# A change to a kernel

A Trainium2 kernel in raw Bass. Each change is traced through the code before it is run; then its result is given, and at the end why.

## The inputs

The reference program's inputs, by name, type and shape:

~~~text
dense_ctx: float32 [1024, 16]
ids: int32 [1024, 32]
tbl_0: float32 [125000, 64]
tbl_1: float32 [1000, 64]
tbl_2: float32 [125000, 64]
tbl_3: float32 [12500, 64]
tbl_4: float32 [125000, 64]
tbl_5: float32 [12500, 64]
tbl_6: float32 [1250, 64]
tbl_7: float32 [1000, 64]
tbl_8: float32 [12500, 64]
tbl_9: float32 [1000, 64]
tbl_10: float32 [12500, 64]
tbl_11: float32 [1000, 64]
tbl_12: float32 [12500, 64]
tbl_13: float32 [1250, 64]
tbl_14: float32 [1250, 64]
tbl_15: float32 [12500, 64]
tbl_16: float32 [12500, 64]
tbl_17: float32 [1000, 64]
tbl_18: float32 [12500, 64]
tbl_19: float32 [1250, 64]
tbl_20: float32 [1250, 64]
tbl_21: float32 [1000, 64]
tbl_22: float32 [1250, 64]
tbl_23: float32 [1250, 64]
tbl_24: float32 [1250, 64]
tbl_25: float32 [1250, 64]
tbl_26: float32 [1000, 64]
tbl_27: float32 [1000, 64]
tbl_28: float32 [1000, 64]
tbl_29: float32 [1000, 64]
tbl_30: float32 [1000, 64]
tbl_31: float32 [1000, 64]
W_top1: float32 [512, 512]
b_top1: float32 [512]
W_top2: float32 [512, 256]
b_top2: float32 [256]
W_top3: float32 [256, 1]
L0_rec_W: float32 [496, 64, 64]
~~~

## The kernel

This version passes the check below.

~~~python
import concourse.bass as bass
from concourse import mybir
from contextlib import ExitStack
FP32 = mybir.dt.float32
INT32 = mybir.dt.int32
ALU = mybir.AluOpType
ACT = mybir.ActivationFunctionType
BATCH, FIELDS, DIM, DENSE = 1024, 32, 64, 16
PAIRS = FIELDS * (FIELDS - 1) // 2
HID1, HID2 = 512, 256
PART = 128
HALF = 512
HALVES = BATCH // HALF
TILES = HALF // PART
LEVELS = FIELDS // 2
KT = 4
STEPS = [(m, mp) for m in reversed(range(LEVELS)) for mp in range(m, LEVELS)]
NS = len(STEPS)
COL = {step: PART * n for n, step in enumerate(STEPS)}
BLOCKS = []
for n, (m, mp) in enumerate(STEPS):
    BLOCKS += [(n, 0)] if mp == m else [(n, 0), (n, 1)]
GROUP = 4
GROUPS = len(BLOCKS) // GROUP
GROUPS_PER_KT = GROUPS // KT
LAG = 2
LRING, PRING, XRING = 3, 5, 4
LAST_BLOCK_OF_STEP = {s: b for b, (s, _) in enumerate(BLOCKS)}
def pair_row(i, j):
    return i * (2 * FIELDS - i - 1) // 2 + j - i - 1
def groups_after(s):
    done = s - LAG
    return [g for g in range(GROUPS) if BLOCKS[GROUP * g + GROUP - 1][0] == done]
def groups_left():
    return [g for g in range(GROUPS) if BLOCKS[GROUP * g + GROUP - 1][0] > NS - 1 - LAG]
def transposes_after(m, mp):
    return mp == max(m, LEVELS - 2)
def place(block):
    g = block // GROUP
    return g // GROUPS_PER_KT, 32 * (block % GROUP) + 2 * (g % GROUPS_PER_KT)
def top1_runs():
    runs = {}
    singles = []
    for b, (s, side) in enumerate(BLOCKS):
        m, mp = STEPS[s]
        kt, part = place(b)
        if m == mp:
            singles.append((kt, part + 1, pair_row(2 * m, 2 * m + 1), 0))
            continue
        runs.setdefault((2 * m + side, kt, b % GROUP), []).append((part, pair_row(2 * m + side, 2 * mp)))
    out = []
    for (_, kt, _), rows in runs.items():
        at = 0
        for n in range(1, len(rows) + 1):
            if n == len(rows) or rows[n][0] != rows[n - 1][0] + 2 or rows[n][1] != rows[n - 1][1] + 4:
                out.append((kt, *rows[at], n - at))
                at = n
    return out + singles
def build(nc, dense_ctx, ids, tables, W_top1, b_top1, W_top2, b_top2, W_top3, W, y):
    ctx = ExitStack()
    with ctx:
        def sb(name, shape, dt=FP32):
            return ctx.enter_context(nc.sbuf_tensor(name, shape, dt))
        def sem(name):
            return ctx.enter_context(nc.semaphore(name))
        ids_sb = sb("ids_sb", [PART, BATCH // PART, FIELDS], INT32)
        dense_sb = sb("dense_sb", [PART, BATCH // PART, DENSE])
        rows = sb("rows", [PART, XRING, TILES, 2 * DIM])
        xT = sb("xT", [PART, HALVES, LEVELS, HALF])
        Wsb = sb("Wsb", [PART, NS * PART])
        prod = sb("prod", [PART, PRING, 2, HALF])
        w1 = sb("w1", [PART, KT, HID1])
        w1d = sb("w1d", [DENSE, HID1])
        w2 = sb("w2", [PART, HID1 // PART, HID2])
        w3 = sb("w3", [PART, HID2 // PART])
        b1 = sb("b1", [PART, HID1 // PART])
        b2 = sb("b2", [PART, HID2 // PART])
        zT = sb("zT", [PART, KT, HALF])
        denseT = sb("denseT", [DENSE, HALVES, HALF])
        h1T = sb("h1T", [PART, HID1 // PART, HALF])
        h2T = sb("h2T", [PART, HID2 // PART, HALF])
        ysb = sb("ysb", [1, HALVES, HALF])
        ident = sb("ident", [PART, PART])
        pick = sb("pick", [PART, 62])
        left = ctx.enter_context(nc.psum_tensor("left", [PART, LRING, 2, HALF], FP32))
        zacc = ctx.enter_context(nc.psum_tensor("zacc", [PART, HALF], FP32))
        xps = ctx.enter_context(nc.psum_tensor("xps", [PART, HALF], FP32))
        ids_in = sem("ids_in")
        dense_in = sem("dense_in")
        consts_in = sem("consts_in")
        w1_in = sem("w1_in")
        w1_zeroed = sem("w1_zeroed")
        w_zeroed = sem("w_zeroed")
        w_in = [sem(f"w_in{m}") for m in range(LEVELS)]
        rows_in = [sem(f"rows_in{r}") for r in range(XRING)]
        ident_zeroed = sem("ident_zeroed")
        ident_made = sem("ident_made")
        pick_zeroed = sem("pick_zeroed")
        pick_made = sem("pick_made")
        x_transposed = sem("x_transposed")
        x_ready = sem("x_ready")
        dense_transposed = sem("dense_transposed")
        dense_ready = sem("dense_ready")
        left_ready = sem("left_ready")
        prod_ready = sem("prod_ready")
        groups_summed = sem("groups_summed")
        z_ready = sem("z_ready")
        h1_summed = sem("h1_summed")
        h1_ready = sem("h1_ready")
        h2_summed = sem("h2_summed")
        h2_ready = sem("h2_ready")
        y_summed = sem("y_summed")
        y_ready = sem("y_ready")
        y_out = sem("y_out")
        runs = top1_runs()
        block = ctx.enter_context(nc.Block())
        @block.sync
        def _(sp):
            sp.dma_start(ids_sb[:, :, :], ids.rearrange("(t p) f -> p t f", p=PART)).then_inc(ids_in, 16)
            sp.dma_start(dense_sb[:, :, :], dense_ctx.rearrange("(t p) k -> p t k", p=PART)).then_inc(dense_in, 16)
            for m in reversed(range(LEVELS)):
                col = COL[(m, m)]
                for side in range(2):
                    i = 2 * m + side
                    n = FIELDS - 1 - i
                    if n == 0:
                        continue
                    at = col + (DIM if side == 0 else PART)
                    sp.dma_start(
                        Wsb[DIM * side:DIM * side + DIM, at:at + n * DIM].rearrange("d (p e) -> d p e", e=DIM),
                        W[pair_row(i, i + 1):pair_row(i, i + 1) + n, :, :].rearrange("p d e -> d p e"),
                    ).then_inc(w_in[m], 16)
            sp.wait_ge(w1_zeroed, 1)
            for kt, part, row, n in runs:
                if n == 0:
                    dst, src = w1[part:part + 1, kt, :], W_top1[row:row + 1, :]
                    sp.dma_start(dst, src).then_inc(w1_in, 16)
                else:
                    for two in range(2):
                        src = W_top1[row + two:row + two + 4 * (n - 1) + 1:4, :]
                        dst = w1[part + two:part + two + 2 * (n - 1) + 1:2, kt, :]
                        sp.dma_start(dst, src).then_inc(w1_in, 16)
            sp.dma_start(w1d[:, :], W_top1[PAIRS:PAIRS + DENSE, :]).then_inc(consts_in, 16)
            sp.dma_start(w2[:, :, :], W_top2.rearrange("(k p) n -> p k n", p=PART)).then_inc(consts_in, 16)
            sp.dma_start(w3[:, :], W_top3.rearrange("(k p) n -> p (k n)", p=PART),
                         allow_slow_non_contiguous=True).then_inc(consts_in, 16)
            sp.dma_start(b1[:, :], b_top1.rearrange("(k p) -> p k", p=PART),
                         allow_slow_non_contiguous=True).then_inc(consts_in, 16)
            sp.dma_start(b2[:, :], b_top2.rearrange("(k p) -> p k", p=PART),
                         allow_slow_non_contiguous=True).then_inc(consts_in, 16)
            for h in range(HALVES):
                sp.wait_ge(y_ready, h + 1)
                sp.dma_start(y[HALF * h:HALF * h + HALF, :].rearrange("b n -> n b"), ysb[0:1, h, :]).then_inc(y_out, 16)
            sp.wait_ge(y_out, 16 * HALVES)
        @block.gpsimd
        def _(pool):
            nc.gpsimd.memset(ident[:, :], 0.0).then_inc(ident_zeroed, 1)
            pool.wait_ge(ident_zeroed, 1)
            nc.gpsimd.affine_select(out=ident[:, :], in_=ident[:, :], compare_op=ALU.not_equal, fill=1.0,
                                    base=0, pattern=[[-1, PART]], channel_multiplier=1).then_inc(ident_made, 1)
            pool.wait_ge(ids_in, 16)
            for h in range(HALVES):
                for m in reversed(range(LEVELS)):
                    n = LEVELS * h + LEVELS - 1 - m
                    if n >= XRING:
                        pool.wait_ge(x_transposed, n - XRING + 1)
                    for t in range(TILES):
                        for side in range(2):
                            f = 2 * m + side
                            nc.gpsimd.indirect_dma_start(
                                rows[:, n % XRING, t, DIM * side:DIM * side + DIM], None, tables[f][:, :],
                                bass.IndirectOffsetOnAxis(ap=ids_sb[:, TILES * h + t, f:f + 1], axis=0),
                            ).then_inc(rows_in[n % XRING], 16)
        @block.tensor
        def _(pe):
            def transpose_level(n):
                pe.wait_ge(rows_in[n % XRING], 16 * 2 * TILES * (n // XRING + 1))
                if n == 0:
                    pe.wait_ge(ident_made, 1)
                    pe.wait_ge(dense_ready, HALVES)
                else:
                    pe.wait_ge(x_ready, n)
                for t in range(TILES):
                    last = nc.tensor.transpose(xps[:, PART * t:PART * t + PART], rows[:, n % XRING, t, :], ident[:, :])
                last.then_inc(x_transposed, 1)
            def sum_group(h, g):
                part, k = g // GROUPS_PER_KT, g % GROUPS_PER_KT
                pe.wait_ge(prod_ready, NS * h + BLOCKS[GROUP * g + GROUP - 1][0] + 1)
                if k == 0 and KT * h + part > 0:
                    pe.wait_ge(z_ready, KT * h + part)
                for q in range(GROUP):
                    s, side = BLOCKS[GROUP * g + q]
                    last = nc.tensor.matmul(zacc[32 * q:32 * q + 32, :], pick[:, 30 - 2 * k:62 - 2 * k],
                                            prod[:, (NS * h + s) % PRING, side, :],
                                            start=(k == 0), stop=(k == GROUPS_PER_KT - 1), skip_group_check=True)
                last.then_inc(groups_summed, 1)
            pe.wait_ge(ident_made, 1)
            pe.wait_ge(dense_in, 16)
            for h in range(HALVES):
                if h:
                    pe.wait_ge(dense_ready, h)
                for t in range(TILES):
                    last = nc.tensor.transpose(xps[0:DENSE, PART * t:PART * t + PART],
                                               dense_sb[:, TILES * h + t, :], ident[:, :])
                last.then_inc(dense_transposed, 1)
            transpose_level(0)
            pe.wait_ge(w_zeroed, 1)
            pe.wait_ge(pick_made, 2)
            for h in range(HALVES):
                for s, (m, mp) in enumerate(STEPS):
                    at = NS * h + s
                    if mp == m:
                        pe.wait_ge(x_ready, LEVELS * h + LEVELS - m)
                        if h == 0:
                            pe.wait_ge(w_in[m], 16 if m == LEVELS - 1 else 32)
                    if at >= LRING:
                        pe.wait_ge(prod_ready, at - LRING + 1)
                    if h and s < LRING:
                        pe.wait_ge(h2_ready, 2 * h)
                        pe.wait_ge(y_ready, h)
                    col = COL[(m, mp)]
                    for side in range(1 if mp == m else 2):
                        half = slice(DIM * side, DIM * side + DIM)
                        last = nc.tensor.matmul(left[:, at % LRING, side, :], Wsb[half, col:col + PART],
                                                xT[half, h, m, :], start=True, stop=True)
                    last.then_inc(left_ready, 1)
                    if transposes_after(m, mp) and LEVELS * h + LEVELS - m < LEVELS * HALVES:
                        transpose_level(LEVELS * h + LEVELS - m)
                    for g in groups_after(s):
                        sum_group(h, g)
                for g in groups_left():
                    sum_group(h, g)
                pe.wait_ge(prod_ready, NS * (h + 1))
                pe.wait_ge(z_ready, KT * (h + 1))
                if h == 0:
                    pe.wait_ge(w1_in, 16 * sum(2 if n else 1 for *_, n in runs))
                    pe.wait_ge(consts_in, 16 * 5)
                for o in range(HID1 // PART):
                    cols = slice(PART * o, PART * o + PART)
                    for k in range(KT):
                        nc.tensor.matmul(left[:, o // 2, o % 2, :], w1[:, k, cols], zT[:, k, :],
                                         start=(k == 0), stop=False)
                    nc.tensor.matmul(left[:, o // 2, o % 2, :], w1d[:, cols], denseT[:, h, :],
                                     start=False, stop=True).then_inc(h1_summed, 1)
                for o in range(HID2 // PART):
                    for k in range(HID1 // PART):
                        if o == 0:
                            pe.wait_ge(h1_ready, HID1 // PART * h + k + 1)
                        last = nc.tensor.matmul(left[:, 2, o, :], w2[:, k, PART * o:PART * o + PART], h1T[:, k, :],
                                                start=(k == 0), stop=(k == HID1 // PART - 1))
                    last.then_inc(h2_summed, 1)
                for k in range(HID2 // PART):
                    pe.wait_ge(h2_ready, HID2 // PART * h + k + 1)
                    last = nc.tensor.matmul(left[0:1, 0, 0, :], w3[:, k:k + 1], h2T[:, k, :],
                                            start=(k == 0), stop=(k == HID2 // PART - 1))
                last.then_inc(y_summed, 1)
        @block.vector
        def _(dve):
            nc.vector.memset(pick[:, :], 0.0).then_inc(pick_zeroed, 1)
            for m in range(LEVELS):
                last = nc.vector.memset(Wsb[0:DIM, COL[(m, m)]:COL[(m, m)] + DIM], 0.0)
            last.then_inc(w_zeroed, 1)
            nc.vector.memset(w1[:, :, :], 0.0).then_inc(w1_zeroed, 1)
            dve.wait_ge(pick_zeroed, 1)
            nc.vector.memset(pick[0:DIM, 30:31], 1.0).then_inc(pick_made, 1)
            nc.vector.memset(pick[DIM:PART, 31:32], 1.0).then_inc(pick_made, 1)
            for h in range(HALVES):
                for s, (m, mp) in enumerate(STEPS):
                    at = NS * h + s
                    dve.wait_ge(left_ready, at + 1)
                    if at >= PRING:
                        old = at - PRING
                        g = LAST_BLOCK_OF_STEP[old % NS] // GROUP
                        dve.wait_ge(groups_summed, GROUPS * (old // NS) + g + 1)
                    sides = 1 if mp == m else 2
                    xj = xT[:, h, mp, :].unsqueeze(1).broadcast_to([PART, sides, HALF])
                    nc.vector.tensor_tensor(prod[:, at % PRING, 0:sides, :], left[:, at % LRING, 0:sides, :],
                                            xj, ALU.mult).then_inc(prod_ready, 1)
        @block.scalar
        def _(act):
            for h in range(HALVES):
                act.wait_ge(dense_transposed, h + 1)
                nc.scalar.copy(denseT[:, h, :], xps[0:DENSE, :]).then_inc(dense_ready, 1)
            def copy_level(n):
                act.wait_ge(x_transposed, n + 1)
                nc.scalar.copy(xT[:, n // LEVELS, LEVELS - 1 - n % LEVELS, :], xps[:, :]).then_inc(x_ready, 1)
            def copy_part(h, g):
                if g % GROUPS_PER_KT == GROUPS_PER_KT - 1:
                    part = g // GROUPS_PER_KT
                    act.wait_ge(groups_summed, GROUPS * h + g + 1)
                    if h:
                        act.wait_ge(h1_summed, HID1 // PART * h)
                    nc.scalar.copy(zT[:, part, :], zacc[:, :]).then_inc(z_ready, 1)
            copy_level(0)
            for h in range(HALVES):
                for s, (m, mp) in enumerate(STEPS):
                    if transposes_after(m, mp) and LEVELS * h + LEVELS - m < LEVELS * HALVES:
                        copy_level(LEVELS * h + LEVELS - m)
                    for g in groups_after(s):
                        copy_part(h, g)
                for g in groups_left():
                    copy_part(h, g)
                act.wait_ge(consts_in, 16 * 5)
                for o in range(HID1 // PART):
                    act.wait_ge(h1_summed, HID1 // PART * h + o + 1)
                    if h:
                        act.wait_ge(h2_summed, HID2 // PART * h)
                    nc.scalar.activation(h1T[:, o, :], left[:, o // 2, o % 2, :], ACT.Relu,
                                         bias=b1[:, o:o + 1]).then_inc(h1_ready, 1)
                for o in range(HID2 // PART):
                    act.wait_ge(h2_summed, HID2 // PART * h + o + 1)
                    if h:
                        act.wait_ge(y_summed, h)
                    nc.scalar.activation(h2T[:, o, :], left[:, 2, o, :], ACT.Relu,
                                         bias=b2[:, o:o + 1]).then_inc(h2_ready, 1)
                act.wait_ge(y_summed, h + 1)
                nc.scalar.copy(ysb[0:1, h, :], left[0:1, 0, 0, :]).then_inc(y_ready, 1)
TABLES = [f"tbl_{f}" for f in range(FIELDS)]
INPUTS = ["dense_ctx", "ids", *TABLES, "W_top1", "b_top1", "W_top2", "b_top2", "W_top3", "L0_rec_W"]
def kernel(**inputs):
    import numpy as np
    import concourse.bacc as bacc
    from concourse.bass_utils import run_bass_kernel_spmd
    nc = bacc.Bacc("TRN2", target_bir_lowering=False, num_devices=1)
    arrays, aps = {}, {}
    for name in INPUTS:
        a = np.ascontiguousarray(inputs[name])
        arrays[f"in_{name}"] = a
        aps[name] = nc.dram_tensor(f"in_{name}", a.shape, mybir.dt.from_np(a.dtype), kind="ExternalInput").ap()
    y = nc.dram_tensor("out_y", (BATCH, 1), FP32, kind="ExternalOutput").ap()
    build(nc, aps["dense_ctx"], aps["ids"], [aps[t] for t in TABLES], aps["W_top1"], aps["b_top1"],
          aps["W_top2"], aps["b_top2"], aps["W_top3"], aps["L0_rec_W"], y)
    r = run_bass_kernel_spmd(nc, [arrays], core_ids=[0])
    return r.results[0]["out_y"]
~~~

## The check

Each version is built for the chip and then run in the instruction-level simulator with its race detector on. The run must end, and the outputs must be finite and agree with the reference within bounds. A version can fail by a data race, a semaphore race, a deadlock, NaN or inf, wrong values, a read of memory that it has not written, or a refusal by the build. The simulator fills memory that was never written with NaN and refuses most reads of bytes that still belong to an earlier tile. The race detector takes semaphore waits and drains, with what follows from them, as order. Queue order serves between TensorE's matmuls and transposes, except in the row-tile case below; on another engine it does not order a compute instruction's write after an earlier compute instruction's read, whatever the distance. It also counts as data races, when nothing orders them, two engines on one PSUM bank and 32-partition quadrant, reads included; two matmuls from different row tiles of one tiling mode into one bank and quadrant; and two Pool instructions in which different Q7 cores both read or both write the same 16 partitions, the cores being counted from each operand's start partition. A wait on an engine's compute instruction covers its earlier compute instructions. Most reads of SBUF or PSUM bytes last written under another tensor's name are refused, padding included.

## Change 1, to the kernel above

~~~diff
--- before.py
+++ after.py
@@ -5,57 +5,64 @@
 INT32 = mybir.dt.int32
 ALU = mybir.AluOpType
 ACT = mybir.ActivationFunctionType
+FP32R = mybir.dt.float32r
 BATCH, FIELDS, DIM, DENSE = 1024, 32, 64, 16
 PAIRS = FIELDS * (FIELDS - 1) // 2
 HID1, HID2 = 512, 256
 PART = 128
 HALF = 512
 HALVES = BATCH // HALF
-TILES = HALF // PART
+TILES = BATCH // PART
 LEVELS = FIELDS // 2
 KT = 4
-STEPS = [(m, mp) for m in reversed(range(LEVELS)) for mp in range(m, LEVELS)]
-NS = len(STEPS)
-COL = {step: PART * n for n, step in enumerate(STEPS)}
-BLOCKS = []
-for n, (m, mp) in enumerate(STEPS):
-    BLOCKS += [(n, 0)] if mp == m else [(n, 0), (n, 1)]
+O1, O2 = HID1 // PART, HID2 // PART
+TURNS = [[(i, m) for m in range((i + 1) // 2, LEVELS)] for i in reversed(range(FIELDS))]
+FIRST = [sum(len(t) for t in TURNS[:n]) for n in range(FIELDS + 1)]
+BLOCKS = [b for t in TURNS for b in t]
+NB = len(BLOCKS)
 GROUP = 4
-GROUPS = len(BLOCKS) // GROUP
+GROUPS = NB // GROUP
 GROUPS_PER_KT = GROUPS // KT
+CHUNK = 4
 LAG = 2
-LRING, PRING, XRING = 3, 5, 4
-LAST_BLOCK_OF_STEP = {s: b for b, (s, _) in enumerate(BLOCKS)}
+AHEAD = 4
+LRING, PRING, ROWRING, XRING, RAWRING = 3, 5, 6, 3, 3
 def pair_row(i, j):
     return i * (2 * FIELDS - i - 1) // 2 + j - i - 1
-def groups_after(s):
-    done = s - LAG
-    return [g for g in range(GROUPS) if BLOCKS[GROUP * g + GROUP - 1][0] == done]
+def chunks(n):
+    return (len(TURNS[n]) + CHUNK - 1) // CHUNK
+CHUNKS_BEFORE = [sum(chunks(k) for k in range(n)) for n in range(FIELDS + 1)]
+def prepares_after(n, k):
+    return n + 1 < FIELDS and k == max(0, len(TURNS[n]) - AHEAD)
+def ring_uses():
+    u, of_field, of_block = 2, [0, 1], []
+    for n, turn in enumerate(TURNS):
+        for k in range(len(turn)):
+            of_block.append(u)
+            u += 1
+            if prepares_after(n, k) and n + 1 > 1:
+                of_field.append(u)
+                u += 1
+    return of_field, of_block, u
+FIELD_USE, BLOCK_USE, TOP_USE = ring_uses()
+USER = {**{u: ("field", n) for n, u in enumerate(FIELD_USE)}, **{u: ("block", b) for b, u in enumerate(BLOCK_USE)}}
+def group_after(b):
+    done = b - LAG
+    return done // GROUP if done >= 0 and done % GROUP == GROUP - 1 else None
 def groups_left():
-    return [g for g in range(GROUPS) if BLOCKS[GROUP * g + GROUP - 1][0] > NS - 1 - LAG]
-def transposes_after(m, mp):
-    return mp == max(m, LEVELS - 2)
-def place(block):
-    g = block // GROUP
-    return g // GROUPS_PER_KT, 32 * (block % GROUP) + 2 * (g % GROUPS_PER_KT)
-def top1_runs():
+    return [g for g in range(GROUPS) if GROUP * g + GROUP - 1 + LAG >= NB]
+def place(b):
+    g = b // GROUP
+    return g // GROUPS_PER_KT, 32 * (b % GROUP) + 2 * (g % GROUPS_PER_KT)
+def top1_runs(n):
     runs = {}
-    singles = []
-    for b, (s, side) in enumerate(BLOCKS):
-        m, mp = STEPS[s]
-        kt, part = place(b)
-        if m == mp:
-            singles.append((kt, part + 1, pair_row(2 * m, 2 * m + 1), 0))
-            continue
-        runs.setdefault((2 * m + side, kt, b % GROUP), []).append((part, pair_row(2 * m + side, 2 * mp)))
-    out = []
-    for (_, kt, _), rows in runs.items():
-        at = 0
-        for n in range(1, len(rows) + 1):
-            if n == len(rows) or rows[n][0] != rows[n - 1][0] + 2 or rows[n][1] != rows[n - 1][1] + 4:
-                out.append((kt, *rows[at], n - at))
-                at = n
-    return out + singles
+    for b in range(FIRST[n], FIRST[n + 1]):
+        i, m = BLOCKS[b]
+        part, at = place(b)
+        for two in range(2):
+            if 2 * m + two > i:
+                runs.setdefault((part, b % GROUP, two), []).append((at + two, pair_row(i, 2 * m + two)))
+    return [(part, *rows[0], len(rows)) for (part, _, _), rows in runs.items()]
 def build(nc, dense_ctx, ids, tables, W_top1, b_top1, W_top2, b_top2, W_top3, W, y):
     ctx = ExitStack()
     with ctx:
@@ -63,41 +70,45 @@
             return ctx.enter_context(nc.sbuf_tensor(name, shape, dt))
         def sem(name):
             return ctx.enter_context(nc.semaphore(name))
-        ids_sb = sb("ids_sb", [PART, BATCH // PART, FIELDS], INT32)
-        dense_sb = sb("dense_sb", [PART, BATCH // PART, DENSE])
-        rows = sb("rows", [PART, XRING, TILES, 2 * DIM])
-        xT = sb("xT", [PART, HALVES, LEVELS, HALF])
-        Wsb = sb("Wsb", [PART, NS * PART])
-        prod = sb("prod", [PART, PRING, 2, HALF])
+        ids_sb = sb("ids_sb", [PART, TILES, FIELDS], INT32)
+        dense_sb = sb("dense_sb", [PART, TILES, DENSE])
+        rows = sb("rows", [PART, ROWRING, TILES, DIM])
+        xT = sb("xT", [PART, LEVELS, BATCH])
+        xsplit = sb("xsplit", [PART, XRING, 2, BATCH], FP32R)
+        wraw = sb("wraw", [PART, RAWRING, LEVELS * PART])
+        wsplit = sb("wsplit", [PART, 2, LEVELS * PART], FP32R)
+        prod = sb("prod", [PART, PRING, BATCH])
         w1 = sb("w1", [PART, KT, HID1])
         w1d = sb("w1d", [DENSE, HID1])
-        w2 = sb("w2", [PART, HID1 // PART, HID2])
-        w3 = sb("w3", [PART, HID2 // PART])
-        b1 = sb("b1", [PART, HID1 // PART])
-        b2 = sb("b2", [PART, HID2 // PART])
-        zT = sb("zT", [PART, KT, HALF])
-        denseT = sb("denseT", [DENSE, HALVES, HALF])
-        h1T = sb("h1T", [PART, HID1 // PART, HALF])
-        h2T = sb("h2T", [PART, HID2 // PART, HALF])
-        ysb = sb("ysb", [1, HALVES, HALF])
+        w2 = sb("w2", [PART, O1, HID2])
+        w3 = sb("w3", [PART, O2])
+        b1 = sb("b1", [PART, O1])
+        b2 = sb("b2", [PART, O2])
+        zT = sb("zT", [PART, KT, BATCH])
+        denseT = sb("denseT", [DENSE, BATCH])
         ident = sb("ident", [PART, PART])
         pick = sb("pick", [PART, 62])
-        left = ctx.enter_context(nc.psum_tensor("left", [PART, LRING, 2, HALF], FP32))
-        zacc = ctx.enter_context(nc.psum_tensor("zacc", [PART, HALF], FP32))
-        xps = ctx.enter_context(nc.psum_tensor("xps", [PART, HALF], FP32))
+        h1T, h2T = xT[:, 0:O1, :], xT[:, O1:O1 + O2, :]
+        ysb = xT[0:1, O1 + O2, :]
+        ring = ctx.enter_context(nc.psum_tensor("ring", [PART, LRING, HALVES, HALF], FP32))
+        zacc = ctx.enter_context(nc.psum_tensor("zacc", [PART, HALVES, HALF], FP32))
         ids_in = sem("ids_in")
         dense_in = sem("dense_in")
         consts_in = sem("consts_in")
         w1_in = sem("w1_in")
         w1_zeroed = sem("w1_zeroed")
-        w_zeroed = sem("w_zeroed")
-        w_in = [sem(f"w_in{m}") for m in range(LEVELS)]
-        rows_in = [sem(f"rows_in{r}") for r in range(XRING)]
+        pads_zeroed = sem("pads_zeroed")
+        w_in = [sem(f"w_in{r}") for r in range(RAWRING)]
+        w_high = sem("w_high")
+        w_low = sem("w_low")
+        rows_in = [sem(f"rows_in{r}") for r in range(ROWRING)]
         ident_zeroed = sem("ident_zeroed")
         ident_made = sem("ident_made")
         pick_zeroed = sem("pick_zeroed")
         pick_made = sem("pick_made")
         x_transposed = sem("x_transposed")
+        x_high = sem("x_high")
+        x_low = sem("x_low")
         x_ready = sem("x_ready")
         dense_transposed = sem("dense_transposed")
         dense_ready = sem("dense_ready")
@@ -112,34 +123,27 @@
         y_summed = sem("y_summed")
         y_ready = sem("y_ready")
         y_out = sem("y_out")
-        runs = top1_runs()
+        W1_DMAS = sum(len(top1_runs(n)) for n in range(FIELDS))
         block = ctx.enter_context(nc.Block())
         @block.sync
         def _(sp):
             sp.dma_start(ids_sb[:, :, :], ids.rearrange("(t p) f -> p t f", p=PART)).then_inc(ids_in, 16)
-            sp.dma_start(dense_sb[:, :, :], dense_ctx.rearrange("(t p) k -> p t k", p=PART)).then_inc(dense_in, 16)
-            for m in reversed(range(LEVELS)):
-                col = COL[(m, m)]
-                for side in range(2):
-                    i = 2 * m + side
-                    n = FIELDS - 1 - i
-                    if n == 0:
-                        continue
-                    at = col + (DIM if side == 0 else PART)
+            for n in range(1, FIELDS):
+                i = FIELDS - 1 - n
+                at = DIM * (1 - i % 2)
+                if n - RAWRING >= 1:
+                    sp.wait_ge(w_low, CHUNKS_BEFORE[n - RAWRING + 1])
+                for two in range(2):
                     sp.dma_start(
-                        Wsb[DIM * side:DIM * side + DIM, at:at + n * DIM].rearrange("d (p e) -> d p e", e=DIM),
+                        wraw[DIM * two:DIM * two + DIM, n % RAWRING, at:at + n * DIM].rearrange("d (p e) -> d p e", e=DIM),
                         W[pair_row(i, i + 1):pair_row(i, i + 1) + n, :, :].rearrange("p d e -> d p e"),
-                    ).then_inc(w_in[m], 16)
-            sp.wait_ge(w1_zeroed, 1)
-            for kt, part, row, n in runs:
-                if n == 0:
-                    dst, src = w1[part:part + 1, kt, :], W_top1[row:row + 1, :]
-                    sp.dma_start(dst, src).then_inc(w1_in, 16)
-                else:
-                    for two in range(2):
-                        src = W_top1[row + two:row + two + 4 * (n - 1) + 1:4, :]
-                        dst = w1[part + two:part + two + 2 * (n - 1) + 1:2, kt, :]
-                        sp.dma_start(dst, src).then_inc(w1_in, 16)
+                    ).then_inc(w_in[n % RAWRING], 16)
+                if n == 1:
+                    sp.dma_start(dense_sb[:, :, :], dense_ctx.rearrange("(t p) k -> p t k", p=PART)).then_inc(dense_in, 16)
+                    sp.wait_ge(w1_zeroed, 1)
+                for part, partition, row, count in top1_runs(n):
+                    sp.dma_start(w1[partition:partition + 2 * (count - 1) + 1:2, part, :],
+                                 W_top1[row:row + 2 * GROUP * (count - 1) + 1:2 * GROUP, :]).then_inc(w1_in, 16)
             sp.dma_start(w1d[:, :], W_top1[PAIRS:PAIRS + DENSE, :]).then_inc(consts_in, 16)
             sp.dma_start(w2[:, :, :], W_top2.rearrange("(k p) n -> p k n", p=PART)).then_inc(consts_in, 16)
             sp.dma_start(w3[:, :], W_top3.rearrange("(k p) n -> p (k n)", p=PART),
@@ -148,10 +152,9 @@
                          allow_slow_non_contiguous=True).then_inc(consts_in, 16)
             sp.dma_start(b2[:, :], b_top2.rearrange("(k p) -> p k", p=PART),
                          allow_slow_non_contiguous=True).then_inc(consts_in, 16)
-            for h in range(HALVES):
-                sp.wait_ge(y_ready, h + 1)
-                sp.dma_start(y[HALF * h:HALF * h + HALF, :].rearrange("b n -> n b"), ysb[0:1, h, :]).then_inc(y_out, 16)
-            sp.wait_ge(y_out, 16 * HALVES)
+            sp.wait_ge(y_ready, 1)
+            sp.dma_start(y.rearrange("b n -> n b"), ysb).then_inc(y_out, 16)
+            sp.wait_ge(y_out, 16)
         @block.gpsimd
         def _(pool):
             nc.gpsimd.memset(ident[:, :], 0.0).then_inc(ident_zeroed, 1)
@@ -159,162 +162,198 @@
             nc.gpsimd.affine_select(out=ident[:, :], in_=ident[:, :], compare_op=ALU.not_equal, fill=1.0,
                                     base=0, pattern=[[-1, PART]], channel_multiplier=1).then_inc(ident_made, 1)
             pool.wait_ge(ids_in, 16)
-            for h in range(HALVES):
-                for m in reversed(range(LEVELS)):
-                    n = LEVELS * h + LEVELS - 1 - m
-                    if n >= XRING:
-                        pool.wait_ge(x_transposed, n - XRING + 1)
-                    for t in range(TILES):
-                        for side in range(2):
-                            f = 2 * m + side
-                            nc.gpsimd.indirect_dma_start(
-                                rows[:, n % XRING, t, DIM * side:DIM * side + DIM], None, tables[f][:, :],
-                                bass.IndirectOffsetOnAxis(ap=ids_sb[:, TILES * h + t, f:f + 1], axis=0),
-                            ).then_inc(rows_in[n % XRING], 16)
+            for n in range(FIELDS):
+                f = FIELDS - 1 - n
+                if n >= ROWRING:
+                    pool.wait_ge(x_transposed, n - ROWRING + 1)
+                for t in range(TILES):
+                    nc.gpsimd.indirect_dma_start(
+                        rows[:, n % ROWRING, t, :], None, tables[f][:, :],
+                        bass.IndirectOffsetOnAxis(ap=ids_sb[:, t, f:f + 1], axis=0),
+                    ).then_inc(rows_in[n % ROWRING], 16)
         @block.tensor
         def _(pe):
-            def transpose_level(n):
-                pe.wait_ge(rows_in[n % XRING], 16 * 2 * TILES * (n // XRING + 1))
-                if n == 0:
-                    pe.wait_ge(ident_made, 1)
-                    pe.wait_ge(dense_ready, HALVES)
+            def wait_ring(u):
+                if u < LRING:
+                    return
+                kind, k = USER[u - LRING]
+                if kind == "block":
+                    pe.wait_ge(prod_ready, k + 1)
                 else:
-                    pe.wait_ge(x_ready, n)
+                    pe.wait_ge(x_low, k + 1)
+                    pe.wait_ge(x_ready, k + 1)
+            def transpose_field(n):
+                u = FIELD_USE[n]
+                pe.wait_ge(rows_in[n % ROWRING], 16 * TILES * (n // ROWRING + 1))
+                wait_ring(u)
                 for t in range(TILES):
-                    last = nc.tensor.transpose(xps[:, PART * t:PART * t + PART], rows[:, n % XRING, t, :], ident[:, :])
+                    at = PART * (t % (TILES // HALVES))
+                    twice = rows[:, n % ROWRING, t, :].unsqueeze(1).broadcast_to([PART, 2, DIM])
+                    last = nc.tensor.transpose(ring[:, u % LRING, t // (TILES // HALVES), at:at + PART], twice, ident[:, :])
                 last.then_inc(x_transposed, 1)
-            def sum_group(h, g):
+            def sum_group(g):
                 part, k = g // GROUPS_PER_KT, g % GROUPS_PER_KT
-                pe.wait_ge(prod_ready, NS * h + BLOCKS[GROUP * g + GROUP - 1][0] + 1)
-                if k == 0 and KT * h + part > 0:
-                    pe.wait_ge(z_ready, KT * h + part)
-                for q in range(GROUP):
-                    s, side = BLOCKS[GROUP * g + q]
-                    last = nc.tensor.matmul(zacc[32 * q:32 * q + 32, :], pick[:, 30 - 2 * k:62 - 2 * k],
-                                            prod[:, (NS * h + s) % PRING, side, :],
-                                            start=(k == 0), stop=(k == GROUPS_PER_KT - 1), skip_group_check=True)
+                pe.wait_ge(prod_ready, GROUP * g + GROUP)
+                if k == 0 and part > 0:
+                    pe.wait_ge(z_ready, part)
+                for h in range(HALVES):
+                    for q in range(GROUP):
+                        last = nc.tensor.matmul(zacc[32 * q:32 * q + 32, h, :], pick[:, 30 - 2 * k:62 - 2 * k],
+                                                prod[:, (GROUP * g + q) % PRING, HALF * h:HALF * h + HALF],
+                                                start=(k == 0), stop=(k == GROUPS_PER_KT - 1), skip_group_check=True)
                 last.then_inc(groups_summed, 1)
             pe.wait_ge(ident_made, 1)
             pe.wait_ge(dense_in, 16)
-            for h in range(HALVES):
-                if h:
-                    pe.wait_ge(dense_ready, h)
-                for t in range(TILES):
-                    last = nc.tensor.transpose(xps[0:DENSE, PART * t:PART * t + PART],
-                                               dense_sb[:, TILES * h + t, :], ident[:, :])
-                last.then_inc(dense_transposed, 1)
-            transpose_level(0)
-            pe.wait_ge(w_zeroed, 1)
+            for t in range(TILES):
+                at = PART * (t % (TILES // HALVES))
+                last = nc.tensor.transpose(zacc[0:DENSE, t // (TILES // HALVES), at:at + PART], dense_sb[:, t, :], ident[:, :])
+            last.then_inc(dense_transposed, 1)
+            transpose_field(0)
+            transpose_field(1)
+            pe.wait_ge(dense_ready, 1)
+            pe.wait_ge(pads_zeroed, 1)
             pe.wait_ge(pick_made, 2)
-            for h in range(HALVES):
-                for s, (m, mp) in enumerate(STEPS):
-                    at = NS * h + s
-                    if mp == m:
-                        pe.wait_ge(x_ready, LEVELS * h + LEVELS - m)
-                        if h == 0:
-                            pe.wait_ge(w_in[m], 16 if m == LEVELS - 1 else 32)
-                    if at >= LRING:
-                        pe.wait_ge(prod_ready, at - LRING + 1)
-                    if h and s < LRING:
-                        pe.wait_ge(h2_ready, 2 * h)
-                        pe.wait_ge(y_ready, h)
-                    col = COL[(m, mp)]
-                    for side in range(1 if mp == m else 2):
-                        half = slice(DIM * side, DIM * side + DIM)
-                        last = nc.tensor.matmul(left[:, at % LRING, side, :], Wsb[half, col:col + PART],
-                                                xT[half, h, m, :], start=True, stop=True)
+            for n, turn in enumerate(TURNS):
+                if turn:
+                    pe.wait_ge(x_low, n + 1)
+                for k in range(len(turn)):
+                    b = FIRST[n] + k
+                    u = BLOCK_USE[b]
+                    if k % CHUNK == 0:
+                        pe.wait_ge(w_low, CHUNKS_BEFORE[n] + k // CHUNK + 1)
+                    wait_ring(u)
+                    for part in range(2):
+                        for h in range(HALVES):
+                            last = nc.tensor.matmul(ring[:, u % LRING, h, :], wsplit[:, n % 2, PART * k:PART * k + PART],
+                                                    xsplit[:, n % XRING, 1 - part, HALF * h:HALF * h + HALF],
+                                                    start=(part == 0), stop=(part == 1))
                     last.then_inc(left_ready, 1)
-                    if transposes_after(m, mp) and LEVELS * h + LEVELS - m < LEVELS * HALVES:
-                        transpose_level(LEVELS * h + LEVELS - m)
-                    for g in groups_after(s):
-                        sum_group(h, g)
-                for g in groups_left():
-                    sum_group(h, g)
-                pe.wait_ge(prod_ready, NS * (h + 1))
-                pe.wait_ge(z_ready, KT * (h + 1))
-                if h == 0:
-                    pe.wait_ge(w1_in, 16 * sum(2 if n else 1 for *_, n in runs))
-                    pe.wait_ge(consts_in, 16 * 5)
-                for o in range(HID1 // PART):
-                    cols = slice(PART * o, PART * o + PART)
+                    if prepares_after(n, k) and n + 1 > 1:
+                        transpose_field(n + 1)
+                    g = group_after(b)
+                    if g is not None:
+                        sum_group(g)
+            for g in groups_left():
+                sum_group(g)
+            pe.wait_ge(prod_ready, NB)
+            pe.wait_ge(w1_in, 16 * W1_DMAS)
+            pe.wait_ge(consts_in, 16 * 5)
+            for o in range(O1):
+                cols = slice(PART * o, PART * o + PART)
+                if o >= LRING:
+                    pe.wait_ge(h1_ready, o - LRING + 1)
+                for h in range(HALVES):
+                    at = slice(HALF * h, HALF * h + HALF)
+                    nc.tensor.matmul(ring[:, o % LRING, h, :], w1d[:, cols], denseT[:, at], start=True, stop=False)
                     for k in range(KT):
-                        nc.tensor.matmul(left[:, o // 2, o % 2, :], w1[:, k, cols], zT[:, k, :],
-                                         start=(k == 0), stop=False)
-                    nc.tensor.matmul(left[:, o // 2, o % 2, :], w1d[:, cols], denseT[:, h, :],
-                                     start=False, stop=True).then_inc(h1_summed, 1)
-                for o in range(HID2 // PART):
-                    for k in range(HID1 // PART):
-                        if o == 0:
-                            pe.wait_ge(h1_ready, HID1 // PART * h + k + 1)
-                        last = nc.tensor.matmul(left[:, 2, o, :], w2[:, k, PART * o:PART * o + PART], h1T[:, k, :],
-                                                start=(k == 0), stop=(k == HID1 // PART - 1))
-                    last.then_inc(h2_summed, 1)
-                for k in range(HID2 // PART):
-                    pe.wait_ge(h2_ready, HID2 // PART * h + k + 1)
-                    last = nc.tensor.matmul(left[0:1, 0, 0, :], w3[:, k:k + 1], h2T[:, k, :],
-                                            start=(k == 0), stop=(k == HID2 // PART - 1))
-                last.then_inc(y_summed, 1)
+                        if o == 0 and h == 0:
+                            pe.wait_ge(z_ready, k + 1)
+                        last = nc.tensor.matmul(ring[:, o % LRING, h, :], w1[:, k, cols], zT[:, k, at],
+                                                start=False, stop=(k == KT - 1))
+                last.then_inc(h1_summed, 1)
+            for o in range(O2):
+                for h in range(HALVES):
+                    for k in range(O1):
+                        if o == 0 and h == 0:
+                            pe.wait_ge(h1_ready, max(k, 1) + 1)
+                        last = nc.tensor.matmul(ring[:, (O1 + o) % LRING, h, :], w2[:, k, PART * o:PART * o + PART],
+                                                h1T[:, k, HALF * h:HALF * h + HALF], start=(k == 0), stop=(k == O1 - 1))
+                last.then_inc(h2_summed, 1)
+            for k in range(O2):
+                pe.wait_ge(h2_ready, k + 1)
+                for h in range(HALVES):
+                    last = nc.tensor.matmul(ring[0:1, (O1 + O2) % LRING, h, :], w3[:, k:k + 1],
+                                            h2T[:, k, HALF * h:HALF * h + HALF], start=(k == 0), stop=(k == O2 - 1))
+            last.then_inc(y_summed, 1)
         @block.vector
         def _(dve):
             nc.vector.memset(pick[:, :], 0.0).then_inc(pick_zeroed, 1)
-            for m in range(LEVELS):
-                last = nc.vector.memset(Wsb[0:DIM, COL[(m, m)]:COL[(m, m)] + DIM], 0.0)
-            last.then_inc(w_zeroed, 1)
+            nc.vector.memset(wsplit[:, 1, 0:DIM].bitcast(FP32), 0.0).then_inc(pads_zeroed, 1)
             nc.vector.memset(w1[:, :, :], 0.0).then_inc(w1_zeroed, 1)
             dve.wait_ge(pick_zeroed, 1)
             nc.vector.memset(pick[0:DIM, 30:31], 1.0).then_inc(pick_made, 1)
             nc.vector.memset(pick[DIM:PART, 31:32], 1.0).then_inc(pick_made, 1)
-            for h in range(HALVES):
-                for s, (m, mp) in enumerate(STEPS):
-                    at = NS * h + s
-                    dve.wait_ge(left_ready, at + 1)
-                    if at >= PRING:
-                        old = at - PRING
-                        g = LAST_BLOCK_OF_STEP[old % NS] // GROUP
-                        dve.wait_ge(groups_summed, GROUPS * (old // NS) + g + 1)
-                    sides = 1 if mp == m else 2
-                    xj = xT[:, h, mp, :].unsqueeze(1).broadcast_to([PART, sides, HALF])
-                    nc.vector.tensor_tensor(prod[:, at % PRING, 0:sides, :], left[:, at % LRING, 0:sides, :],
-                                            xj, ALU.mult).then_inc(prod_ready, 1)
+            def weights_low(n, c):
+                dve.wait_ge(w_high, n)
+                i = FIELDS - 1 - n
+                first = DIM * (1 - i % 2) if c == 0 else PART * CHUNK * c
+                cols = slice(first, PART * min(len(TURNS[n]), CHUNK * (c + 1)))
+                nc.vector.tensor_tensor(wsplit[DIM:PART, n % 2, cols], wraw[DIM:PART, n % RAWRING, cols],
+                                        wsplit[DIM:PART, n % 2, cols].bitcast(FP32), ALU.subtract).then_inc(w_low, 1)
+            def field_low(n):
+                dve.wait_ge(x_high, n + 1)
+                u = FIELD_USE[n]
+                nc.vector.tensor_tensor(xsplit[:, n % XRING, 1, :], ring[:, u % LRING, :, :].rearrange("p h c -> p (h c)"),
+                                        xsplit[:, n % XRING, 0, :].bitcast(FP32), ALU.subtract).then_inc(x_low, 1)
+            weights_low(1, 0)
+            field_low(0)
+            field_low(1)
+            for n, turn in enumerate(TURNS):
+                for k, (i, m) in enumerate(turn):
+                    b = FIRST[n] + k
+                    u = BLOCK_USE[b]
+                    dve.wait_ge(left_ready, b + 1)
+                    if k == 0:
+                        dve.wait_ge(x_ready, n + 1)
+                    if b >= PRING:
+                        dve.wait_ge(groups_summed, (b - PRING) // GROUP + 1)
+                    nc.vector.tensor_tensor(prod[:, b % PRING, :], ring[:, u % LRING, :, :].rearrange("p h c -> p (h c)"),
+                                            xT[:, m, :], ALU.mult).then_inc(prod_ready, 1)
+                    if n + 1 < FIELDS:
+                        for c in range(chunks(n + 1)):
+                            if k == min(CHUNK * c, len(turn) - 1):
+                                weights_low(n + 1, c)
+                    if n + 1 < FIELDS and n + 1 > 1 and k == min(max(0, len(turn) - AHEAD) + 1, len(turn) - 1):
+                        field_low(n + 1)
         @block.scalar
         def _(act):
-            for h in range(HALVES):
-                act.wait_ge(dense_transposed, h + 1)
-                nc.scalar.copy(denseT[:, h, :], xps[0:DENSE, :]).then_inc(dense_ready, 1)
-            def copy_level(n):
+            def copy_field(n):
+                u = FIELD_USE[n]
                 act.wait_ge(x_transposed, n + 1)
-                nc.scalar.copy(xT[:, n // LEVELS, LEVELS - 1 - n % LEVELS, :], xps[:, :]).then_inc(x_ready, 1)
-            def copy_part(h, g):
-                if g % GROUPS_PER_KT == GROUPS_PER_KT - 1:
-                    part = g // GROUPS_PER_KT
-                    act.wait_ge(groups_summed, GROUPS * h + g + 1)
-                    if h:
-                        act.wait_ge(h1_summed, HID1 // PART * h)
-                    nc.scalar.copy(zT[:, part, :], zacc[:, :]).then_inc(z_ready, 1)
-            copy_level(0)
-            for h in range(HALVES):
-                for s, (m, mp) in enumerate(STEPS):
-                    if transposes_after(m, mp) and LEVELS * h + LEVELS - m < LEVELS * HALVES:
-                        copy_level(LEVELS * h + LEVELS - m)
-                    for g in groups_after(s):
-                        copy_part(h, g)
-                for g in groups_left():
-                    copy_part(h, g)
-                act.wait_ge(consts_in, 16 * 5)
-                for o in range(HID1 // PART):
-                    act.wait_ge(h1_summed, HID1 // PART * h + o + 1)
-                    if h:
-                        act.wait_ge(h2_summed, HID2 // PART * h)
-                    nc.scalar.activation(h1T[:, o, :], left[:, o // 2, o % 2, :], ACT.Relu,
-                                         bias=b1[:, o:o + 1]).then_inc(h1_ready, 1)
-                for o in range(HID2 // PART):
-                    act.wait_ge(h2_summed, HID2 // PART * h + o + 1)
-                    if h:
-                        act.wait_ge(y_summed, h)
-                    nc.scalar.activation(h2T[:, o, :], left[:, 2, o, :], ACT.Relu,
-                                         bias=b2[:, o:o + 1]).then_inc(h2_ready, 1)
-                act.wait_ge(y_summed, h + 1)
-                nc.scalar.copy(ysb[0:1, h, :], left[0:1, 0, 0, :]).then_inc(y_ready, 1)
+                if n >= XRING:
+                    act.wait_ge(left_ready, FIRST[n - XRING + 1])
+                flat = ring[:, u % LRING, :, :].rearrange("p h c -> p (h c)")
+                nc.scalar.copy(xsplit[:, n % XRING, 0, :], flat).then_inc(x_high, 1)
+                f = FIELDS - 1 - n
+                half = slice(DIM * (f % 2), DIM * (f % 2) + DIM)
+                nc.scalar.copy(xT[half, f // 2, :], flat[half, :]).then_inc(x_ready, 1)
+            def weights_high(n):
+                i = FIELDS - 1 - n
+                act.wait_ge(w_in[n % RAWRING], 32 * ((n - 1) // RAWRING + 1 if n % RAWRING else n // RAWRING))
+                if n > 2:
+                    act.wait_ge(left_ready, FIRST[n - 1])
+                cols = slice(DIM * (1 - i % 2), PART * len(TURNS[n]))
+                nc.scalar.copy(wsplit[:, n % 2, cols], wraw[:, n % RAWRING, cols]).then_inc(w_high, 1)
+            def copy_part(g):
+                part = g // GROUPS_PER_KT
+                act.wait_ge(groups_summed, g + 1)
+                nc.scalar.copy(zT[:, part, :], zacc[:, :, :].rearrange("p h c -> p (h c)")).then_inc(z_ready, 1)
+            weights_high(1)
+            act.wait_ge(dense_transposed, 1)
+            nc.scalar.copy(denseT[:, :], zacc[0:DENSE, :, :].rearrange("p h c -> p (h c)")).then_inc(dense_ready, 1)
+            copy_field(0)
+            copy_field(1)
+            for n, turn in enumerate(TURNS):
+                if turn and n + 1 < FIELDS:
+                    weights_high(n + 1)
+                for k in range(len(turn)):
+                    if prepares_after(n, k) and n + 1 > 1:
+                        copy_field(n + 1)
+                    g = group_after(FIRST[n] + k)
+                    if g is not None and g % GROUPS_PER_KT == GROUPS_PER_KT - 1:
+                        copy_part(g)
+            copy_part(GROUPS - 1)
+            act.wait_ge(consts_in, 16 * 5)
+            for o in range(O1):
+                act.wait_ge(h1_summed, o + 1)
+                nc.scalar.activation(h1T[:, o, :], ring[:, o % LRING, :, :].rearrange("p h c -> p (h c)"), ACT.Relu,
+                                     bias=b1[:, o:o + 1]).then_inc(h1_ready, 1)
+            for o in range(O2):
+                act.wait_ge(h2_summed, o + 1)
+                nc.scalar.activation(h2T[:, o, :], ring[:, (O1 + o) % LRING, :, :].rearrange("p h c -> p (h c)"), ACT.Relu,
+                                     bias=b2[:, o:o + 1]).then_inc(h2_ready, 1)
+            act.wait_ge(y_summed, 1)
+            nc.scalar.copy(ysb, ring[0:1, (O1 + O2) % LRING, :, :].rearrange("p h c -> p (h c)")).then_inc(y_ready, 1)
 TABLES = [f"tbl_{f}" for f in range(FIELDS)]
 INPUTS = ["dense_ctx", "ids", *TABLES, "W_top1", "b_top1", "W_top2", "b_top2", "W_top3", "L0_rec_W"]
 def kernel(**inputs):
~~~

### Trace

1. The diff, in order.
- Constants: TILES becomes 8. STEPS gives way to TURNS and BLOCKS, one turn per field. LRING, PRING, ROWRING, XRING, RAWRING = 3, 5, 6, 3, 3.
- Helpers: `ring_uses`, `USER`, `group_after` and `top1_runs(n)` are new index plans.
- SBUF: `xsplit` and `wsplit` (float32r), `wraw`, one `xT` for the whole batch. `h1T`, `h2T` and `ysb` become views of `xT`.
- PSUM: `ring` (6 banks, for fields and blocks) and `zacc` (2 banks). `xps` is gone.
- Semaphores: `w_high`, `w_low`, `x_high`, `x_low`, `pads_zeroed`, and `w_in` per raw slot.
- Sync: each turn's W is loaded twice, into partitions 0-63 and 64-127. w1 rows go per turn.
- Pool: one field per gather round.
- Tensor: fields transposed doubled, then two-part matmuls, then the top layers.
- Vector: `weights_low`, `field_low`, products.
- Scalar: `copy_field` makes two copies, plus `weights_high`, `copy_part` and activations.

2. Counts. Turn n has i = 31-n. Lengths run 0, 1, 1, 2, 2, ..., 15, 15, 16, which sum to 256 = NB. So GROUPS = 64 and 16 per KT, and the `pick` slice at k = 15 is 0:32. Width 62 suffices.

3. Space. The old tensors total 209,176 bytes per partition and were accepted. The new total is 1024+512+12288+65536+24576+24576+16384+20480+8192+2048+4096+32+16384+4096+512+248 = 200,984 bytes, which is lower. PSUM is 6 + 2 = 8 banks exactly.

4. Arithmetic. `weights_high` fills all 128 partitions with rounded W; `weights_low` replaces partitions 64-127 with `wraw - high`. Part 0 multiplies by x low and part 1 by x high, with x doubled over both halves. The sum is (wh+wl)(xh+xl). Even i has n odd, so the pad lies in `wsplit[:, 1, 0:64]`. That area is zeroed once, and no later copy covers it because `cols` starts at 64 when i is even.

5. top1 rows. Blocks in one residue class are four apart, so pair rows step 8 = `2 * GROUP` and partitions step 2. The Sync slices match.

6. Raw ring. Is `wraw` slot 1 refilled at n = 4 too early? Sync waits `w_low` >= CHUNKS_BEFORE[2], so turn 1's low pass, the last reader, is done. `w_in` thresholds: n = 1 gives 32, n = 3 gives 32 on slot 0, n = 4 gives 64. These match two DMAs per use.

7. `wsplit` reuse. `weights_high(3)` waits `left_ready` >= FIRST[2] = 1, the whole of turn 1. In general FIRST[n-1] covers turn n-2, which used the same slot.

8. Ring plan. F0 has u = 0, F1 u = 1, block 0 u = 2, F2 u = 3, block 1 u = 4, F3 u = 5, block 2 u = 6, F4 u = 7, block 3 u = 8, block 4 u = 9, F5 u = 10. `wait_ring(3)` asks for `x_low` >= 1 and `x_ready` >= 1, so both Vector and Scalar reads of F0 are finished before F2 overwrites it. The block case waits `prod_ready`. The write side is closed.

9. Can it stall? Product b = 5 waits `groups_summed` >= 1. PE sums group 0 right after block 5, needing products 0-3 only. F5 (u = 10) waits on F4: `field_low(4)` comes after product 3, which waits on no group. Block 6 begins turn 5 and needs `x_low` >= 6, from `field_low(5)` after product 5, behind group 0 already issued. At a late turn of 15 the field goes after k = 11 and `field_low` after k = 12, and the block at u + 3 comes later still. No cycle.

10. `xsplit` reuse. `copy_field(3)` waits `left_ready` >= FIRST[1] = 0, which is empty. Does Vector's read of F0's high part precede it? PE issued F2 only after `x_low` >= 1, and F3's transpose is later on PE, so `x_transposed` >= 4 carries that order.

11. Who reads a field's ring banks, and when? Scalar in `copy_field`:
`nc.scalar.copy(xsplit[:, n % XRING, 0, :], flat).then_inc(x_high, 1)`
then
`nc.scalar.copy(xT[half, f // 2, :], flat[half, :]).then_inc(x_ready, 1)`.
Both read `ring[:, u % LRING]`. Vector in `field_low`:
`dve.wait_ge(x_high, n + 1)`
then a `tensor_tensor` whose first input is the same slot, all 128 partitions.
The wait releases Vector at the end of Scalar's first copy, while the second is next on Scalar. For n = 0: u = 0, banks 0 and 1; f = 31, so `half` is partitions 64-127. Vector reads the same two banks over quadrants 0-3, so quadrants 2 and 3 are shared.

12. Does another wait order the pair? Before `field_low(0)` Vector has waited only on `pick_zeroed` and, in `weights_low(1, 0)`, on `w_high` >= 1, which comes before `copy_field(0)`. Its first `x_ready` wait is at k = 0 of turn 1, after `field_low(0)` and `field_low(1)`. In the other direction Scalar never waits on `x_low`: between the two copies there is no wait at all. So nothing orders them. The Trainium skill's PSUM page has ScalarE-read with VectorE-read on one bank and quadrant raising `PSUM_COLLISION`, with wrong data for the readers, and the check counts reads. The pattern repeats for later fields, as at n = 2, where `field_low(2)` again waits just `x_high` >= 3.

13. Remaining places. The top layers: o = 3 reuses slot 0 after `h1_ready` >= 1; h2 takes slot 1 after `max(k, 1) + 1` = 2, then slot 2 after `h1_ready` 4; y takes slot 0 after that too. `h1T` overwrites `xT` only after `prod_ready` >= 256 through `h1_summed`. The dense transposes in `zacc` are released by `dense_ready` before any group. `copy_part` is guarded by `groups_summed` and `z_ready`.

14. Legality. The low subtractions have SBUF inputs in the same starting quadrant, or one PSUM input. The doubled transpose input is [128, 2, 64] with a zero step, and the pad is zeroed through an FP32 bitcast; the Trainium skill does not say whether the builder objects to either. No printed line shows a refusal.

15. Weighing. Step 11 is met on the first field, and no wait separates the two reads on any schedule. Steps 6-10 and 13 close. A build refusal from step 14 remains possible but unsupported. The forecast is a data race: Scalar's second copy against Vector's low subtraction on the same PSUM banks.

Verdict before the run: it fails with a data race (chance of passing: 8 in 100).

### Result

The version was refused by the build.

~~~text
AssertionError: matmul: the stationary operand (lhsT) lowers to [[3072, 128], [0, 2], [1, 64]], which must be a [K, M] pattern with exactly one free dimension (got 3 dims including the partition dim); slice or rearrange lhsT so its free dims merge (the compiler back end: "RHS AP can only have one free dimension")
  line 370, in kernel: build(nc, aps["dense_ctx"], aps["ids"], [aps[t] for t in TABLES], aps["W_top1"], aps["b_top1"],
  line 174, in build: @block.tensor
  line 211, in _: transpose_field(0)
  line 192, in transpose_field: last = nc.tensor.transpose(ring[:, u % LRING, t // (TILES // HALVES), at:at + PART], twice, ident[:, :])
~~~

## Trying a fix

The message refuses a stationary operand that lowers to `[[3072, 128], [0, 2], [1, 64]]`. Row pitch 3072 is 6 * 8 * 64 floats, so the operand is `rows`; `[0, 2]` comes from `unsqueeze(1).broadcast_to([PART, 2, DIM])`, the change's `twice` in `transpose_field`. Step 0 and step 1 cannot merge, and one free dimension is allowed. Step 14 left this open. A repair can deliver the field on partitions 0-63 and 64-127 from a [128, 64] operand: two transposes per tile do so without extra gathers or space. The dense transpose has one free dimension already. Behind the refusal stands the race of steps 11 and 12: `field_low` waits only for `x_high`, so an `x_ready` wait is added there too.

~~~diff
--- before.py
+++ after.py
@@ -189,6 +189,8 @@
                 for t in range(TILES):
                     at = PART * (t % (TILES // HALVES))
-                    twice = rows[:, n % ROWRING, t, :].unsqueeze(1).broadcast_to([PART, 2, DIM])
-                    last = nc.tensor.transpose(ring[:, u % LRING, t // (TILES // HALVES), at:at + PART], twice, ident[:, :])
+                    for two in range(2):
+                        last = nc.tensor.transpose(
+                            ring[DIM * two:DIM * two + DIM, u % LRING, t // (TILES // HALVES), at:at + PART],
+                            rows[:, n % ROWRING, t, :], ident[:, :])
                 last.then_inc(x_transposed, 1)
             def sum_group(g):
@@ -283,4 +285,5 @@
             def field_low(n):
                 dve.wait_ge(x_high, n + 1)
+                dve.wait_ge(x_ready, n + 1)
                 u = FIELD_USE[n]
                 nc.vector.tensor_tensor(xsplit[:, n % XRING, 1, :], ring[:, u % LRING, :, :].rearrange("p h c -> p (h c)"),
~~~

Each stationary operand is now [128, 64] with one free dimension, and both output halves stay in one bank on separate column tiles. `x_transposed` still rises once per field, after the last transpose. Scalar's second copy waits on nothing of Vector's, so the added wait closes no cycle and separates the PSUM reads. Space is unchanged. The main remaining risk is a further refusal, for the float32r operands or the pad zeroed through an FP32 bitcast. Chance of passing: 72 in 100.

The patched version was refused by the build.

~~~text
DOES NOT COMPILE: (Matmult: I-1205)Source Kernel "kernel:"File "kernel.py",line 192 [INTERNAL_ERROR] [NCC_IBIR151] PSUM partition on transpose matrix multiplication outputs must be 0, got partition 64 instead!
[cut]
~~~

### A second try, on top of the first

The first refusal is gone; the run shows that the first patch fell short. Line 192 is its call `nc.tensor.transpose(`, and NCC_IBIR151 demands PSUM partition 0 for the output of a transpose, while `two` = 1 makes the slice `ring[DIM * two:DIM * two + DIM, ...]` start at 64. The message is cut after that. The dense transpose writes `zacc[0:DENSE, ...]` and meets the rule. With a [128, 64] operand the upper half therefore needs an instruction that is not a transpose. A plain matmul gives `rows.T @ ident`, the same values in [64, 128], and `sum_group` already writes matmuls at partitions 32, 64 and 96. Both halves take that form. Gathering each field twice would instead bring the space to 213,272 bytes per partition at `ROWRING` 6, over 208 KiB, and needs a shorter ring.

~~~diff
--- before.py
+++ after.py
@@ -190,7 +190,7 @@
                     at = PART * (t % (TILES // HALVES))
                     for two in range(2):
-                        last = nc.tensor.transpose(
+                        last = nc.tensor.matmul(
                             ring[DIM * two:DIM * two + DIM, u % LRING, t // (TILES // HALVES), at:at + PART],
-                            rows[:, n % ROWRING, t, :], ident[:, :])
+                            rows[:, n % ROWRING, t, :], ident[:, :], start=True, stop=True)
                 last.then_inc(x_transposed, 1)
             def sum_group(g):
~~~

The partition rule names transposes only, and the stationary operand keeps one free dimension. All 128 rows contract, so no row tiles differ; each matmul starts and stops its own disjoint columns, so clearing written-bits loses no data. Multiplication by ones and zeros should keep the values within bounds. Semaphore counts and space stay as they were. A later refusal over float32r operands or the bitcast pad is the chief remaining risk. Chance of passing: 77 in 100.

The patched version passed the check.

The run confirms that both operand refusals are gone; the patched version was not run on a chip. It cures the fault and keeps the doubled field. It gives up one transpose per tile for two matmuls, and the overlap of `field_low` with Scalar's second copy. No run tested the `x_ready` wait alone; it makes the `x_high` wait redundant. "Two transposes per tile do so" proved false, and "its own disjoint columns" is wrong: both halves share `at:at + PART` and differ in partitions.

## Why change 1 failed

The Trainium skill's TensorE page gives a transpose as `in.T @ identity`, so the data is the stationary operand, and the build allows that operand one free dimension. Two dimensions of more than one element, the inner one contiguous as here, merge only where the outer step equals the inner run. Before the change each level's operand was `rows[:, n % XRING, t, :]`, 2 * DIM contiguous elements, and its output `xps` started at partition 0, which the build asks of a transpose's output and not of a plain matmul's.

The second fault is the one of steps 11 and 12: engines that read one PSUM bank and quadrant need a wait between them, reads included.

On a chip. The build refuses this version, so no program exists and nothing reaches a chip.

The trace in hindsight. Step 14 went wrong. It wrote the operand as "[128, 2, 64] with a zero step" and closed on "No printed line shows a refusal", so absence of a stated rule served as acceptance. It never asked which matmul operand the transpose input becomes, nor whether its two free dimensions merge. Every other stationary operand printed is a plain slice; that contrast marked `twice` as the one new form of access pattern for it.

Step 15 then called a refusal "unsupported" and ranked a race first, though a refusal precedes every schedule.

The race of steps 11 and 12 was never run, since the build stopped first. By the printed waits it looks real, and the patched version closes it with `dve.wait_ge(x_ready, n + 1)`.

To carry over. When a change feeds a view with more than one free dimension, broadcast or not, to a TensorE transpose or as a matmul's stationary operand, write out its step and count pairs and check that the free dimensions merge into one; a zero step over a contiguous run does not. Check also that a transpose's PSUM output starts at partition 0.
